# A change to a kernel

A Trainium2 kernel in raw Bass. Each change is traced through the code before it is run; then its result is given, and at the end why.

## The inputs

The reference program's inputs, by name, type and shape:

~~~text
x: float32 [4, 512, 512]
ctx_1024: float32 [4, 512, 256]
L0_attn_w_q: float32 [512, 512]
L0_attn_w_k: float32 [512, 512]
L0_attn_w_v: float32 [512, 512]
L0_attn_w_o: float32 [512, 512]
L0_xattn_in_proj_w: float32 [512, 256]
L0_xattn_conv_w: float32 [512, 4]
L0_xattn_conv_b: float32 [512]
L0_xattn_x_proj_w: float32 [48, 512]
L0_xattn_dt_proj_w: float32 [512, 16]
L0_xattn_dt_proj_b: float32 [512]
L0_xattn_A_log: float32 [512, 16]
L0_xattn_D: float32 [512]
L0_ffn_router_w: float32 [8, 512]
L0_ffn_w_gate: float32 [8, 352, 512]
L0_ffn_w_up: float32 [8, 352, 512]
L0_ffn_w_down: float32 [8, 512, 352]
~~~

## The kernel

This version passes the check below. Parts that the changes do not touch are left out, as marked.

~~~python
from contextlib import ExitStack
import concourse.bass as bass
from concourse import mybir
P = 128
NB, S, E = 4, 512, 512
KT = E // P
TOK = NB * S
TT = TOK // P
TB = S // P
HD, HG = 32, 4
NG = 4
NST = 16
DCX = 256
KC = DCX // P
DC = 4
# ... lines 16 to 20 left out
FK = 3
FL = FI - 2 * P
# ... lines 23 to 29 stand in the diff
KB = 1024
W_UP = 16.0
CHUNKS = 3 * NE
# ... lines 33 to 38 left out
I32 = mybir.dt.int32
# ... lines 40 to 59 left out
class Chain:
    def __init__(self, eng, sem):
        self.eng, self.sem, self.done, self.at, self.n, self.per = eng, sem, 0, 0, 0, None
    def turn(self, i, per):
        self.at, self.n, self.per = i * per + self.done, 0, per
# ... lines 65 to 67 left out
        self.at = self.done
    def mark(self, ins):
        ins.then_inc(self.sem, 1)
        self.n += 1
        if self.per is None:
            self.done, self.at, self.n = self.done + 1, self.done + 1, 0
        return self.at + self.n
    def link(self, ins):
        self.eng.wait_ge(self.sem, self.mark(ins))
def apart(eng, steps):
    eng.sem_inc(steps, 1)
def decoder_layer(nc, x, ctx_t, w_attn_t, in_w_t, ssm_par, xp_t, dt_w_t, router_t, wg_t, wu_t, wd_t,
                  k_square, k_sel, k_shift, k_head, k_route, out):
    x_tok = x.rearrange("b (t p) c -> b p t c", p=P)
    with ExitStack() as ctx:
        base = (nc.sbuf_base + 63) // 64 * 64
        def at(name, offset, shape, dt):
            return nc.alloc_sbuf_tensor_at(name, shape, dt, offset=base + int(offset))
        def psum(name, shape, dt):
            return ctx.enter_context(nc.psum_tensor(name, shape, dt))
        def sem(name):
            return ctx.enter_context(nc.semaphore(name))
        o = 0
        def take(name, shape, dt, size):
            nonlocal o
            t = at(name, o, shape, dt)
            o += size
            return t
# ... lines 96 to 124 left out
        w_stage = at("w_stage", 88 * KB, [P, 4, KT, E], F32)
        in_w = at("in_w", 126 * KB, [P, KC, E], F32)
        k_st = at("k_st", 126 * KB, [P, 2, HG, S], F16)
# ... lines 128 to 134 stand in the diff
        j_q = at("j_q", 136 * KB, [P, TB, E], BF16)
        j_qT = at("j_qT", 140 * KB, [P, KT, S], BF16)
        j_m = at("j_m", 144 * KB, [P, 2, E], F32)
        j_g = at("j_g", 144 * KB, [P, E], F32)
        xa = at("xa", 152 * KB, [P, TT, E], F32)
# ... lines 140 to 145 left out
        onesF = take("onesF", [P, P], F32, 512)
# ... lines 147 to 166 left out
        mx = take("mx", [P, TB, HG], F32, 64)
        mhl = take("mhl", [P, TB, 2 * HG], BF16, 64)
# ... lines 169 to 175 stand in the diff
        assert o <= 198 * KB + 256, o / KB
        xd = at("xd", 199 * KB, [XR, TOK], F32)
        j_n = at("j_n", 199 * KB, [P, 2, E], F32)
        j_nT = at("j_nT", 203 * KB, [P, 2, E], F32)
        c_sq = at("c_sq", 84 * KB, [P, 4, P], F32)
        c_shift = at("c_shift", 199 * KB, [P, HG, P], F32)
# ... lines 182 to 188 stand in the diff
        e_xT = at("e_xT", 140 * KB + 64, [P, 2, 2, E], F16)
        e_s = at("e_s", 144 * KB + 64, [P, 2, FI], F32)
# ... lines 191 to 197 stand in the diff
        lg = at("lg", 198 * KB + 256, [P, TT, NE], F32)
        o = ro
        pr = take("pr", [P, TT, NE], F32, 512)
        m16 = take("m16", [P, TT], F32, 64)
        z16 = take("z16", [P, TT], F32, 64)
        top8 = take("top8", [P, TT, 8], F32, 512)
        ix8 = take("ix8", [P, TT, 8], U32, 512)
        ixf = take("ixf", [P, 2, TT], F32, 128)
# ... lines 206 to 211 left out
        smat = take("smat", [P, TT, NE], F32, 512)
        sx = take("sx", [P, TT, NE], F32, 512)
# ... lines 214 to 224 stand in the diff
        c_route = at("c_route", 145 * KB, [P, TT * NE + NE * TT + TILES * NE], F32)
        cmp = at("cmp", 148 * KB, [P, TILES, NE], F32)
        of_e = at("of_e", 148 * KB, [P, TILES, NE + 1], F32)
# ... lines 228 to 230 left out
        tile_no = c_route[:, 2 * TT * NE:].rearrange("p (j e) -> p j e", e=NE)
        bank = [psum(f"bank{i}", [P, 512], F32) for i in range(8)]
        ps_misc, ps_sc, ps_o, ps_y, ps_du, ps_dA = bank[0], bank[1:3], [bank[0], bank[3]], bank[4], bank[5], bank[6:8]
# ... lines 234 to 246 stand in the diff
        f_stats, f_rstd, f_centred, f_quant, f_tr, f_trev, f_diag, f_row, f_rowev = map(
            sem, ("f_stats", "f_rstd", "f_centred", "f_quant", "f_tr", "f_trev", "f_diag", "f_row", "f_rowev"))
        f_in, f_inev, f_conv, f_silu, f_xd, f_xdev, f_tap = map(
            sem, ("f_in", "f_inev", "f_conv", "f_silu", "f_xd", "f_xdev", "f_tap"))
        d_rows = [sem("d_rows0"), sem("d_rows1")]
        d_B = [sem(f"d_B{s}") for s in range(NBB)]
        d_C = [sem(f"d_C{s}") for s in range(NCC)]
        dt_ps, dt_abs, dt_exp, dt_u1, dt_ln, dt_relu, dt_done, du_done = map(
            sem, ("dt_ps", "dt_abs", "dt_exp", "dt_u1", "dt_ln", "dt_relu", "dt_done", "du_done"))
        dA_done, dBu_pool, dBu_dve, dup_done, scan_done, hC_done, y_acc, y_ev, Du_done = map(
            sem, ("dA_done", "dBu_pool", "dBu_dve", "dup_done", "scan_done", "hC_done", "y_acc",
                  "y_ev", "Du_done"))
        q_ps, q_ev, k_ps, k_ev, v_ps, v_ev, s_ps, max_done, mhl_done, mT_ps, mT_ev = map(
            sem, ("q_ps", "q_ev", "k_ps", "k_ev", "v_ps", "v_ev", "s_ps", "max_done", "mhl_done",
                  "mT_ps", "mT_ev"))
        q_hi, q_lo, k_hi, k_lo, d_q, d_k = map(sem, ("q_hi", "q_lo", "k_hi", "k_lo", "d_q", "d_k"))
        d_parts, sp_steps = sem("d_parts"), sem("sp_steps")
        st_ps, exp_done, pv_done, o_ev, dtw_ev = map(sem, ("st_ps", "exp_done", "pv_done", "o_ev", "dtw_ev"))
        main_done = sem("main_done")
        d_jx, j_used, j_quant, j_tr, j_trev, j_proj, j_x1, j_stats, j_rstd, j_silu, j_zt, j_gate = map(
            sem, ("d_jx", "j_used", "j_quant", "j_tr", "j_trev", "j_proj", "j_x1", "j_stats", "j_rstd",
# ... lines 268 to 276 stand in the diff
        hi_done, w_split, e_hi, a_hi = map(sem, ("hi_done", "w_split", "e_hi", "a_hi"))
        e_tr, e_trev, e_g, e_silu, e_act, e_at, e_atev, e_d, e_dev = map(
            sem, ("e_tr", "e_trev", "e_g", "e_silu", "e_act", "e_at", "e_atev", "e_d", "e_dev"))
        vf_ones = sem("vf_ones")
        r_at, r_empty = sem("r_at"), sem("r_empty")
        id_done, y_home = sem("id_done"), sem("y_home")
        d_out = [sem(f"d_out{i}") for i in range(4)]
# ... lines 284 to 295 left out
        def _(sp):
            def load_w(w):
                sp.dma_start(w_stage[:, w], w_attn_t[w].rearrange("(k p) o -> p k o", p=P)).then_inc(d_w[w], 16)
            def load_x(b):
                sp.dma_start(xa[:, b * TB:(b + 1) * TB], x_tok[b]).then_inc(d_x[b], 16)
# ... lines 301 to 312 left out
            for w in range(1, 4):
                load_w(w)
# ... lines 315 to 323 stand in the diff
                sp.dma_start(Cs[n % NCC][:], bc_rows[b, NST + n:NST + n + 1].broadcast_to([P, S])).then_inc(d_C[n % NCC], 16)
            for b in range(NB):
# ... lines 326 to 337 left out
            def parts_out(to, staged):
                sp.dma_start(to, staged[:]).then_inc(d_parts, 16)
# ... lines 340 to 346 stand in the diff
            parts_out(k_parts, parts_b)
            sp.wait_ge(d_parts, 32)
# ... lines 349 to 380 left out
            with sp.Fori(0, TURNS - 1) as it:
                load_turn(it, False)
            load_turn(TURNS - 1, True)
            sp.wait_ge(main_done, 4)
            def load_wd(experts):
# ... lines 386 to 391 stand in the diff
                w, w_t, done = ((wg, wg_t, d_wg), (wu, wu_t, d_wu))[b // 2]
# ... lines 393 to 424 stand in the diff
            pool.sem_inc(hC_done, NCC)
            pool.sem_inc(dBu_pool, NPL)
# ... lines 427 to 432 left out
            def softplus_end(nx, par_, i, part):
# ... lines 434 to 441 left out
                elif part == 3:
                    pool.wait_ge(dt_ln, i)
                    own.link(nc.gpsimd.tensor_tensor(delta[:, par_], delta[:, par_], sp_ab[:], ALU.add))
                    pool.sem_inc(dt_done, 1)
# ... lines 446 to 483 left out
            pool.sem_inc(main_done, 1)
# ... lines 485 to 487 left out
            def rstd_2(b):
                pool.wait_ge(j_stats2, b + 1)
                nc.gpsimd.tensor_tensor(rs2[:, bass.ts(b, TB)], vare[:], halfs[:], ALU.pow).then_inc(j_rstd2, 1)
            rstd_1(0)
            with pool.Fori(0, NB - 1) as b:
# ... lines 493 to 509 stand in the diff
                        pool.wait_ge(d_ey[half], 16 * j)
                    if j and half:
                        pool.sem_inc(y_home, 1)
                    pool.indirect_dma_start(out=out_h, out_offset=bass.IndirectOffsetOnAxis(ap=ids[:, half, j:j + 1], axis=0),
# ... lines 514 to 522 stand in the diff
            own = Chain(act, act_own)
            for free, count in ((exp_done, 1), (y_ev, 1), (f_trev, 2), (f_rowev, 1), (f_inev, 2),
                                (f_xdev, 1), (f_silu, 2), (j_trev, 2), (j_ntev, 2)):
                act.sem_inc(free, count)
            def magnitudes(w):
                act.wait_ge(d_w[w], 16)
                own.link(nc.scalar.activation(f_junk[:], w_stage[:, w], ACT.Abs, accum_out=wstat[:, 0, w:w + 1]))
                act.sem_inc(wabs_done, 1)
            magnitudes(0)
            def take_in(b, g):
                act.wait_ge(f_in, b * NG + g + 1)
                nc.scalar.activation(f_xp[:, g, DC - 1:], bank[3 + g % 2][:], ACT.Copy).then_inc(f_inev, 1)
            def first_tap(b, g):
                act.wait_ge(f_inev, b * NG + g + 3)
                act.wait_ge(f_silu, b * NG + g + 1)
                nc.scalar.activation(f_cv[:, g % 2], f_xp[:, g, 0:S], ACT.Identity, bias=par[:, g, DC:DC + 1],
                                     scale=par[:, g, 0:1]).then_inc(f_tap, 1)
# ... lines 540 to 542 left out
            def take_xd(b):
                act.wait_ge(f_xd, b + 1)
                nc.scalar.activation(xd[:, bass.ts(b, S)], bank[5][0:XR, :], ACT.Copy).then_inc(f_xdev, 1)
            def front(b, before):
# ... lines 547 to 551 left out
                for t in range(TB):
                    nc.scalar.activation(f_xc[:, t], xa[:, b * TB + t], ACT.Identity,
                                         bias=nmean[:, t:t + 1]).then_inc(f_centred, 1)
# ... lines 555 to 566 left out
                for t in range(TB):
                    act.wait_ge(f_tr, b * TB + t + 1)
                    nc.scalar.activation(xqT[:, :, bass.ds(b * S + t * P, P)],
                                         bank[t % 2].bitcast(BF16)[:, 0:E].rearrange("p (k c) -> p k c", k=KT),
                                         ACT.Copy).then_inc(f_trev, 1)
# ... lines 572 to 574 left out
                nc.scalar.activation(scale_row[:, bass.ts(b, S)], bank[2][:], ACT.Copy).then_inc(f_rowev, 1)
# ... lines 576 to 581 left out
            def softplus_mid(g, i, to, part):
                if part == 0:
                    act.wait_ge(dt_ps, i)
                    nc.scalar.activation(du[:, to], ps_misc[:], ACT.Relu, bias=par[:, g, dtb:dtb + 1]).then_inc(dt_relu, 1)
                    nc.scalar.activation(sp_ab[:], ps_misc[:], ACT.Abs, bias=par[:, g, dtb:dtb + 1]).then_inc(dt_abs, 1)
                elif part == 1:
                    act.wait_ge(dt_abs, i)
                    nc.scalar.activation(sp_ex[:], sp_ab[:], ACT.Exp, scale=-1.0).then_inc(dt_exp, 1)
                elif part == 2:
                    act.wait_ge(dt_exp, i)
                    nc.scalar.activation(sp_u1[:], sp_ex[:], ACT.Copy, bias=1.0).then_inc(dt_u1, 1)
# ... lines 593 to 597 left out
            own.link(nc.scalar.activation(negA[:], par[:, :, DC + 3:], ACT.Exp))
            own.link(nc.scalar.activation(negA[:], negA[:], ACT.Copy, scale=-1.0))
# ... lines 600 to 606 stand in the diff
            act.wait_ge(k_ev, 1)
            nc.scalar.activation(parts_b[:, 0], pT[:, 1], ACT.Copy).then_inc(k_hi, 1)
            nc.scalar.activation(dt_wc[:], dt_w[:, P:2 * P], ACT.Copy).then_inc(dtw_ev, 1)
            act.wait_ge(dt_done, 1)
            for n in range(2):
                nc.scalar.activation(ps_dA[n][:], delta[:, 0], ACT.Exp, scale=negA[:, 0, n:n + 1]).then_inc(dA_done, 1)
            act.wait_ge(du_done, 1)
            act.wait_ge(f_xdev, NB + 1)
            nc.scalar.activation(ps_du[:], du[:, 0], ACT.Copy).then_inc(dup_done, 1)
            def y_home(it):
                act.wait_ge(y_acc, it * NST + NST + NHC)
                apart(act, act_steps)
                nc.scalar.activation(uy[:, it], ps_y[:], ACT.Copy).then_inc(y_ev, 1)
            def turn(it, first):
                b, g = it // NG, it % NG
                for n in range(NST):
# ... lines 623 to 627 left out
                    nc.scalar.activation(ps_dA[(n + 2) % NDA][:], delta[:, nx % 2], ACT.Exp,
                                         scale=negA[:, nx % NG, (n + 2) % NST:(n + 2) % NST + 1]).then_inc(dA_done, 1)
                    if n == DT_STEP:
                        act.wait_ge(pv_done, it * 16 + NPT)
                        apart(act, act_steps)
                        nc.scalar.activation(pT[:, 2], uy[:, it], ACT.Identity,
                                             scale=par[:, g, DC + 2:DC + 3]).then_inc(Du_done, 1)
# ... lines 635 to 638 left out
                    if n == NST - 2:
# ... lines 640 to 642 left out
                        nc.scalar.activation(ps_du[:], du[:, (it + 1) % 2], ACT.Copy).then_inc(dup_done, 1)
                    if n == Q_STEP + 1:
# ... lines 645 to 647 left out
                        nc.scalar.activation(parts[:, 0], pT[:, 0], ACT.Copy).then_inc(q_hi, 1)
# ... lines 649 to 652 left out
                    if n == MT_STEP:
# ... lines 654 to 657 left out
                        for t in range(TB):
                            ins = nc.scalar.activation(vf[:, t, :, 0:HD],
# ... lines 660 to 687 left out
            def gate(b, t):
                nc.scalar.activation(j_z[:, t], xa[:, b * TB + t], ACT.Silu, bias=nmean[:, t:t + 1],
                                     scale=rstd[:, t:t + 1]).then_inc(j_silu, 1)
            def norm(b):
                act.wait_ge(j_nm2, b * 2 + 2)
                def norm_back(t):
                    act.wait_ge(j_nt, b * TB + t + 3)
                    nc.scalar.activation(j_nT[:, t % 2], bank[5 + t % 2][:], ACT.Copy).then_inc(j_ntev, 1)
                for t in range(TB):
                    act.wait_ge(j_nt, b * TB + t + 1)
                    nc.scalar.activation(j_n[:, t % 2], xa[:, b * TB + t], ACT.Identity,
                                         bias=nm2[:, bass.ds(b * TB + t, 1)],
                                         scale=rs2[:, bass.ds(b * TB + t, 1)]).then_inc(j_norm, 1)
# ... lines 701 to 705 left out
            with act.Fori(0, NB - 1) as b:
                act.wait_ge(j_nm2, b * 2 + 1)
# ... lines 708 to 713 left out
            def high_part(c):
                e = c % NE
                if c == 0:
                    act.wait_ge(d_wg, 16 * NE)
                elif c == NE:
                    act.wait_ge(d_wu, 16 * NE)
                if c >= 2:
                    act.wait_ge(w_split, c if c == 2 * NE else c - 1)
                if c < 2 * NE:
                    w, w16 = ((wg, wg16), (wu, wu16))[c // NE]
                    nc.scalar.activation(w16[:, e, 0], w[:, e], ACT.Copy, scale=W_UP).then_inc(hi_done, 1)
                else:
                    act.wait_ge(d_wd[e > 1], 64 if e < 2 else 32 * (NE - 2))
                    nc.scalar.activation(wd16[:, e, 0, 0:FK - 1], wd[:, e, 0:FK - 1], ACT.Copy, scale=W_UP)
                    nc.scalar.activation(wd16[0:FL, e, 0, FK - 1], wd[0:FL, e, FK - 1], ACT.Copy, scale=W_UP).then_inc(hi_done, 1)
            act.wait_ge(j_nm2, NB * 2 - 1)
# ... lines 730 to 732 left out
            high_part(0)
            high_part(1)
            norm(NB - 1)
            high_part(2)
# ... lines 737 to 751 stand in the diff
                nc.scalar.activation(e_xT[:, c, 0], bank[0][:], ACT.Copy).then_inc(e_hi, 1)
            def act_high(j, c):
                act.wait_ge(e_at, j + 3)
                act.wait_ge(e_d, j + 1)
                nc.scalar.activation(e_aT[:, c, 0].rearrange("p f c -> p (f c)"), bank[5][:, 0:FK * P], ACT.Copy).then_inc(a_hi, 1)
            def silu(j, c):
# ... lines 758 to 772 stand in the diff
            act_high(LAST - 1, 1)
            silu(LAST, 0)
            act_high(LAST, 0)
        @block.tensor
        def _(pe):
            mm = nc.tensor.matmul
            for free, count in ((y_acc, NHC), (pv_done, NPT), (j_zt, 1), (j_nt, 2), (e_tr, 2),
                                (e_g, 2), (e_at, 2), (e_d, 2)):
                pe.sem_inc(free, count)
            pe.wait_ge(consts, 3)
            pe.wait_ge(wabs_done, 1)
            mm(bank[6][:, 0:1], onesF[:], wstat[:, 0, 0:1], start=True, stop=True).then_inc(wsum_done, 1)
# ... lines 785 to 998 left out
            pe.wait_ge(r_mask, 1)
            mm(bank[0][:, 0:TT * NE], triB[:], ohB[:].rearrange("p t e -> p (t e)"), start=True, stop=True)
            mm(bank[1][:, 0:TT * NE], onesB[:], ohB[:].rearrange("p t e -> p (t e)"),
               start=True, stop=True).then_inc(r_rank, 1)
            pe.wait_ge(r_at, 1)
# ... lines 1004 to 1013 stand in the diff
                last.then_inc(e_tr, 1)
# ... lines 1015 to 1042 left out
            pe.wait_ge(w_split, CHUNKS)
            gate_up(0, 0, expert(0))
            pe.wait_ge(w_split, CHUNKS + 1)
# ... lines 1046 to 1061 left out
        def _(dve):
            own = Chain(dve, dve_own)
            v = nc.vector
            for free, count in ((scan_done, NDB), (dBu_dve, NDV), (o_ev, 2), (j_x1, 2), (j_gate, 1), (j_used, 1),
                                (j_lgev, 1), (e_trev, 1), (e_act, 2), (e_atev, 1), (e_dev, 2)):
                dve.sem_inc(free, count)
            own.link(v.memset(f_xp[:, :, 0:DC - 1], 0.0))
# ... lines 1069 to 1076 stand in the diff
            v.tensor_copy(maskK[:], c_sq[:, 2])
            v.tensor_copy(triB[:], c_sq[:, 3])
            v.tensor_copy(shift[:], c_shift[:]).then_inc(consts, 1)
            def ternary(ws, sums, w_0):
                r = slice(w_0, w_0 + ws)
                own.link(v.tensor_scalar(wstat[:, 1, r], sums, 1.0 / (E * E), 1e-5, ALU.mult, ALU.max))
                own.link(v.reciprocal(wstat[:, 2, r], wstat[:, 1, r]))
                for w in range(w_0, w_0 + ws):
                    own.link(v.tensor_scalar(w_stage[:, w], w_stage[:, w], wstat[:, 2, w:w + 1], 1.0, ALU.mult, ALU.min))
                    own.link(v.tensor_scalar(w_stage[:, w], w_stage[:, w], -1.0, ROUND, ALU.max, ALU.add))
                    v.tensor_scalar(wT[:, w], w_stage[:, w], ROUND, None, ALU.subtract).then_inc(wt_done, 1)
            def stats_x(b):
                for t in range(TB):
                    own.mark(v.bn_stats(bn6[:, t], xa[:, b * TB + t]))
                dve.wait_ge(dve_own, own.at + own.n)
# ... lines 1092 to 1094 left out
                dve.wait_ge(dve_own, own.at + own.n)
                own.mark(v.tensor_scalar(nmean[:], mv[:, :, 0], -1.0, None, ALU.mult))
                v.tensor_scalar(vare[:], mv[:, :, 1], EPS, None, ALU.add).then_inc(f_stats, 1)
            def quantise_x(b):
# ... lines 1099 to 1106 left out
                for t in range(TB):
                    own.link(v.tensor_scalar(f_xm[:, t], f_xc[:, t], qs[:, t:t + 1], ROUND, ALU.mult, ALU.add))
                    v.tensor_scalar(f_xq[:, t], f_xm[:, t], ROUND, 127.0, ALU.subtract, ALU.min).then_inc(f_quant, 1)
# ... lines 1110 to 1112 left out
            def convolve(b, g):
                dve.wait_ge(f_tap, b * NG + g + 1)
                for j in range(1, DC):
                    ins = v.scalar_tensor_tensor(out=f_cv[:, g % 2], in0=f_xp[:, g, j:j + S], scalar=par[:, g, j:j + 1],
# ... lines 1117 to 1302 left out
            dve.wait_ge(d_route, 16)
            own.link(v.tensor_reduce(m16[:], lg[:], AX, ALU.max))
            v.tensor_tensor(pr[:], lg[:], over_e(m16), ALU.subtract).then_inc(r_c, 1)
            dve.wait_ge(r_exp, 1)
# ... lines 1307 to 1311 left out
            dve.wait_ge(dve_own, own.at)
            for t in range(TT):
                own.mark(v.max_index(ix8[:, t], top8[:, t], pr[:, t]))
            dve.wait_ge(dve_own, own.at)
            own.link(v.tensor_tensor(z16[:], top8[:, :, 0], top8[:, :, 1], ALU.add))
            own.link(v.tensor_scalar(z16[:], z16[:], 1e-20, None, ALU.add))
            own.link(v.reciprocal(m16[:], z16[:]))
            for j in range(2):
                own.mark(v.tensor_tensor(meta[:, :, WEIGHT - E + j], top8[:, :, j], m16[:], ALU.mult))
# ... lines 1321 to 1326 stand in the diff
                                          cnt[:].rearrange("p e t -> p (e t)"), 0.0, ALU.mult, ALU.add))
            own.mark(v.tensor_tensor(cnt[:], incl[:], cnt[:], ALU.subtract))
            own.mark(v.memset(ones8[:], 1.0))
            own.link(v.tensor_scalar(nt[:, 0], incl[:, :, TT - 1], 1.0 / P, 127.0 / 256, ALU.mult, ALU.add))
            own.link(v.tensor_scalar(nt[:, 1], nt[:, 0], ROUND, None, ALU.add))
            own.link(v.tensor_scalar(nt[:, 0], nt[:, 1], ROUND, None, ALU.subtract))
            own.link(v.tensor_tensor_scan(nt[:, 2], ones8[:], nt[:, 0], 0.0, ALU.mult, ALU.add))
            own.link(v.tensor_tensor(nt[:, 3], nt[:, 2], nt[:, 0], ALU.subtract))
            own.link(v.tensor_scalar(nt[:, 3], nt[:, 3], float(P), None, ALU.mult))
            own.link(v.tensor_tensor(smat[:], bank[0][:, 0:TT * NE].rearrange("p (t e) -> p t e", e=NE),
                                     cnt[:].rearrange("p e t -> p t e"), ALU.add))
            own.link(v.tensor_tensor(smat[:], smat[:], nt[:, 3:4].broadcast_to([P, TT, NE]), ALU.add))
# ... lines 1339 to 1361 stand in the diff
            v.tensor_tensor(at_slot[:], iota_p[:, None, :].broadcast_to([P, NE, P]),
                            pos[:, 0, :, None].broadcast_to([P, NE, P]), ALU.is_equal).then_inc(r_at, 1)
            split_weights(2)
            own.mark(v.tensor_tensor(of_e[:], tef[:, :, None].broadcast_to([P, TILES, NE + 1]),
                                     iota_p[:, None, 0:NE + 1].broadcast_to([P, TILES, NE + 1]), ALU.is_equal))
            own.mark(v.tensor_copy(empty_e[:, NE:NE + 1], pad_p[:]))
            dve.wait_ge(r_empty, 1)
# ... lines 1369 to 1375 stand in the diff
            v.memset(e_a[:, :, FI:], 0.0).then_inc(w_split, 1)
# ... lines 1377 to 1398 stand in the diff
                v.scalar_tensor_tensor(out=e_a[:, c, 0:FI], in0=bank[3 + c][:, 0:FI], scalar=1 / W_UP, in1=e_s[:, c],
                                       op0=ALU.mult, op1=ALU.mult).then_inc(e_act, 1)
            def act_low(j, c):
                dve.wait_ge(a_hi, j + 1)
                v.tensor_tensor(e_aT[:, c, 1].rearrange("p f c -> p (f c)"), bank[5][:, 0:FK * P],
                                e_aT[:, c, 0].rearrange("p f c -> p (f c)"), ALU.subtract).then_inc(e_atev, 1)
            def rows_out(j, c, half):
# ... lines 1406 to 1431 stand in the diff
                rows_out(j - 1, (j - 1) % 2, (j - 1) // 2)
            act_low(LAST, 0)
            rows_out(LAST, 0, LAST // 2)
# ... lines 1435 to 1477 left out
~~~

## The check

Each version is built for the chip and then run in the instruction-level simulator with its race detector on. The run must end, and the outputs must be finite and agree with the reference within bounds. A version can fail by a data race, a semaphore race, a deadlock, NaN or inf, wrong values, a read of memory that it has not written, or a refusal by the build. The simulator fills memory that was never written with NaN and refuses most reads of bytes that still belong to an earlier tile.

## Change 1, to the kernel above

~~~diff
--- before.py
+++ after.py
@@ -23,7 +23,7 @@
 TILES = (2 * TOK) // P + NE - 1
 LAST = TILES - 1
 EW = E + 6
-TOKEN, EMPTY, SECOND, WEIGHT = E, E + 2, E + 3, E + 4
+MEAN, DEV, EXPERT, WEIGHT = E, E + 1, E + 2, E + 4
 EH = E // 2
 EPS = 1e-5
 ROUND = 1.5 * 2.0**23
@@ -128,7 +128,6 @@
         xp_w = at("xp_w", 130 * KB, [P, NG, XR], F32)
         dt_w = at("dt_w", 134 * KB, [XR, E], F32)
         parts = at("parts", 86 * KB, [P, 2, S], F16)
-        zeros = at("zeros", 131.75 * KB, [P, EW], F32)
         j_z = at("j_z", 120 * KB, [P, TB, E], F32)
         j_x = at("j_x", 128 * KB, [P, TB, E], F32)
         wT = at("wT", 136 * KB, [P, 4, KT, E], BF16)
@@ -169,7 +168,6 @@
         rden = take("rden", [P, HG, TB], F32, 64)
         nm2 = take("nm2", [P, TT], F32, 64)
         rs2 = take("rs2", [P, TT], F32, 64)
-        slot = take("slot", [P, 2, TT], I32, 128)
         tile_e = take("tile_e", [P, TILES], I32, 192)
         pad_p = take("pad_p", [P, 1], F32, 32)
         rw = take("rw", [P, KT, NE], F32, 128)
@@ -182,7 +180,15 @@
         wg = at("wg", 8.25 * KB, [P, NE, KT, FI], F32)
         wu = at("wu", 52.25 * KB, [P, NE, KT, FI], F32)
         wd = at("wd", 97 * KB, [P, NE, FK, E], F32)
-        e_x = at("e_x", 136 * KB, [P, 2, EW], F32)
+        e_x = at("e_x", 168 * KB, [P, 2, EW], F32)
+        is_slot = at("is_slot", 152 * KB, [P, 2, TT, P], BF16)
+        is_tile = at("is_tile", 160 * KB, [P, 2, TT, 2, TILES], BF16)
+        tok = at("tok", 165 * KB, [P, 2, TILES], F32)
+        gid = at("gid", 165 * KB + 512, [P, TILES], I32)
+        tile_1 = at("tile_1", 165 * KB + 768, [P, TILES], F32)
+        w_part = at("w_part", 166 * KB, [P, 2, 2], F32)
+        w_tile = at("w_tile", 166 * KB + 64, [P, TILES], F32)
+        slq = at("slq", 166 * KB + 256, [P, 3, 2, TT], F32)
         wg16 = at("wg16", 0, [P, NE, 2, KT, FI], F16)
         wu16 = at("wu16", 44 * KB, [P, NE, 2, KT, FI], F16)
         wd16 = at("wd16", 88 * KB, [P, NE, 2, FK, E], F16)
@@ -191,7 +197,6 @@
         e_a = at("e_a", 147 * KB, [P, 2, FK * P], F32)
         e_aT = at("e_aT", 199 * KB, [P, 2, 2, FK, P], F16)
         e_y = at("e_y", 202 * KB, [P, 2, E], F32)
-        j_n4 = at("j_n4", 198 * KB + 768, [P, 4, EW], F32)
         ids = at("ids", 206 * KB + 896, [P, 2, TILES], I32)
         tile_f = at("tile_f", 207 * KB + 320, [P, TILES], F32)
         ro = 186 * KB + 256
@@ -214,11 +219,10 @@
         slf = take("slf", [P, 2, TT], F32, 128)
         tef = take("tef", [P, TILES], F32, 192)
         meta = take("meta", [P, TT, EW - E], F32, 384)
-        w_tile = take("w_tile", [P, TILES], F32, 192)
-        w_part = take("w_part", [P, 2, 2], F32, 32)
         iota_p = take("iota_p", [P, P], F32, 512)
         pos = take("pos", [P, 3, NE], F32, 96)
         pad_b = take("pad_b", [P, 1], BF16, 32)
+        pad_1 = take("pad_1", [P, 1], F32, 32)
         empty_e = take("empty_e", [P, NE + 1], F32, 64)
         empty_t = take("empty_t", [P, TILES], F32, 192)
         assert o <= 194 * KB + 256, o / KB
@@ -234,13 +238,13 @@
         ps_k, ps_v, ps_max = bank[1], bank[3], bank[1:3]
         ps_z = bank[4:7]
         bc_rows = nc.dram_tensor("bc_rows", (NB, NBC, S), F32, kind="Internal").ap()
-        slots_x = nc.dram_tensor("slots_x", (TILES * P, EW), F32, kind="Internal").ap()
+        x_rows = nc.dram_tensor("x_rows", (TOK, EW), F32, kind="Internal").ap()
         q_parts, k_parts = (nc.dram_tensor(n, (P, 2, S), F16, kind="Internal").ap() for n in ("q_parts", "k_parts"))
         d_const, d_ssm, d_ctx = sem("d_const"), sem("d_ssm"), [sem("d_ctx0"), sem("d_ctx1")]
         d_w = [sem(f"d_w{i}") for i in range(4)]
         d_x = [sem(f"d_x{i}") for i in range(NB)]
-        d_zero, d_route = sem("d_zero"), sem("d_route")
-        consts, zeroed = sem("consts"), sem("zeroed")
+        d_route, d_xr = sem("d_route"), sem("d_xr")
+        consts = sem("consts")
         wabs_done, wsum_done, wt_done = sem("wabs_done"), sem("wsum_done"), sem("wt_done")
         dve_steps, act_steps, pool_steps = sem("dve_steps"), sem("act_steps"), sem("pool_steps")
         dve_own, act_own, pool_own = sem("dve_own"), sem("act_own"), sem("pool_own")
@@ -268,9 +272,10 @@
                   "j_silu", "j_zt", "j_gate"))
         j_stats2, j_rstd2, j_nm2, j_norm, j_nt, j_ntev, j_lg, j_lgev = map(
             sem, ("j_stats2", "j_rstd2", "j_nm2", "j_norm", "j_nt", "j_ntev", "j_lg", "j_lgev"))
-        r_c, r_exp, r_mask, r_rank, r_slots, r_norm = map(
-            sem, ("r_c", "r_exp", "r_mask", "r_rank", "r_slots", "r_norm"))
-        sc_done = [sem(f"sc_done{i}") for i in range(4)]
+        r_c, r_exp, r_mask, r_rank, r_slots, r_meta = map(
+            sem, ("r_c", "r_exp", "r_mask", "r_rank", "r_slots", "r_meta"))
+        r_is, r_tok, r_ids = sem("r_is"), sem("r_tok"), sem("r_ids")
+        e_nx = sem("e_nx")
         d_wg, d_wu, d_wd = sem("d_wg"), sem("d_wu"), [sem("d_wd0"), sem("d_wd1")]
         d_ex = [sem("d_ex0"), sem("d_ex1")]
         d_ey = [sem("d_ey0"), sem("d_ey1")]
@@ -315,9 +320,6 @@
             for b in range(1, NB):
                 load_x(b)
                 load_ctx(b)
-            sp.wait_ge(zeroed, 2)
-            sp.dma_start(slots_x.rearrange("(t p) c -> p t c", p=P),
-                         zeros[:, None, :].broadcast_to([P, TILES, EW])).then_inc(d_zero, 16)
             def load_B(n, b):
                 sp.dma_start(Bs[n % NBB][:], bc_rows[b, n:n + 1].broadcast_to([P, S])).then_inc(d_B[n % NBB], 16)
             def load_C(n, b):
@@ -340,7 +342,6 @@
             def stack(to, which, staged, done):
                 for r, part in enumerate(which):
                     sp.dma_start(to[r * HD:(r + 1) * HD], staged[:, part].rearrange("(h d) t -> d h t", d=HD)).then_inc(done, 16)
-            sp.wait_ge(d_zero, 16)
             sp.wait_ge(q_lo, 1)
             parts_out(q_parts, parts)
             sp.wait_ge(k_lo, 1)
@@ -386,6 +387,12 @@
                 for e in experts:
                     sp.dma_start(wd[:, e, 0:FK - 1], wd_t[e, 0:(FK - 1) * P].rearrange("(f p) o -> p f o", p=P)).then_inc(d_wd[e > 1], 16)
                     sp.dma_start(wd[0:FL, e, FK - 1], wd_t[e, (FK - 1) * P:FI]).then_inc(d_wd[e > 1], 16)
+            def rows_kept(b):
+                sp.wait_ge(j_nm2, 2 * b + 2)
+                rows = slice(b * S, (b + 1) * S)
+                sp.dma_start(x_rows[rows].rearrange("(t p) c -> p t c", p=P)[:, :, 0:E],
+                             xa[:, b * TB:(b + 1) * TB]).then_inc(d_xr, 16)
+                sp.dma_start(out[rows].rearrange("(t p) c -> p t c", p=P), xa[:, b * TB:(b + 1) * TB]).then_inc(d_out[b], 16)
             for b in range(NB):
                 sp.wait_ge(j_used, b + 1)
                 sp.dma_start(j_x[:], x_tok[b]).then_inc(d_jx, 16)
@@ -393,32 +400,19 @@
                 half = slice(b % 2 * NE // 2, (b % 2 + 1) * NE // 2)
                 for e in range(half.start, half.stop):
                     sp.dma_start(w[:, e], w_t[e].rearrange("(k p) i -> p k i", p=P)).then_inc(done, 16)
-            sp.wait_ge(j_nm2, 2 * (NB - 1))
+                if b:
+                    rows_kept(b - 1)
             load_wd([0, 1])
-            sp.wait_ge(j_nm2, 2 * NB)
+            rows_kept(NB - 1)
             sp.dma_start(c_route[:], k_route).then_inc(d_route, 16)
             load_wd(range(2, NE))
-            for b in range(NB):
-                sp.dma_start(out[b * S:(b + 1) * S].rearrange("(t p) c -> p t c", p=P),
-                             xa[:, b * TB:(b + 1) * TB]).then_inc(d_out[b], 16)
-            sp.wait_ge(w_split, CHUNKS)
-            for c in range(4):
-                sp.wait_ge(sc_done[c], 8 * TT)
-            slots_xt = slots_x.rearrange("(t p) c -> t p c", p=P)
-            with sp.Fori(0, TILES // 2) as i:
-                for c in range(2):
-                    sp.wait_ge(e_tr, i * 2 + c + 1)
-                    sp.wait_ge(id_done, i * 2 + c + 1)
-                    sp.dma_start(e_x[:, c], slots_xt[i * 2 + c]).then_inc(d_ex[c], 16)
-            sp.wait_ge(e_tr, LAST + 1)
-            sp.wait_ge(id_done, LAST + 1)
-            sp.dma_start(e_x[:, 0], slots_xt[LAST]).then_inc(d_ex[0], 16)
+            sp.wait_ge(r_meta, 1)
+            sp.dma_start(x_rows.rearrange("(t p) c -> p t c", p=P)[:, :, E:EW], meta[:]).then_inc(d_xr, 16)
             for c in range(2):
                 sp.wait_ge(d_ey[c], 16 * TILES)
         @block.gpsimd
         def _(pool):
             own = Chain(pool, pool_own)
-            nc.gpsimd.memset(zeros[:, 0:E], 0.0).then_inc(zeroed, 1)
             nc.gpsimd.memset(onesF[:], 1.0).then_inc(consts, 1)
             nc.gpsimd.memset(onesB[:], 1.0).then_inc(consts, 1)
             own.link(nc.gpsimd.memset(halfs[:], -0.5))
@@ -493,17 +487,17 @@
                 rstd_2(b)
                 rstd_1(b + 1)
             rstd_2(NB - 1)
-            pool.wait_ge(r_slots, 1)
-            pool.wait_ge(d_zero, 16)
-            for t in range(TT):
-                pool.wait_ge(r_norm, t + 1)
-                for j in range(2):
-                    pool.indirect_dma_start(
-                        out=slots_x, out_offset=bass.IndirectOffsetOnAxis(ap=slot[:, j, t:t + 1], axis=0),
-                        in_=j_n4[:, t % 4], in_offset=None).then_inc(sc_done[t % 4], 16)
+            for b in range(NB):
+                pool.wait_ge(d_out[b], 16)
+            pool.wait_ge(d_xr, 16 * NB)
+            def rows_in(j):
+                if j >= 2:
+                    pool.wait_ge(e_tr, j + 1)
+                    pool.wait_ge(id_done, j - 1)
+                pool.indirect_dma_start(out=e_x[:, j % 2], out_offset=None, in_=x_rows,
+                                        in_offset=bass.IndirectOffsetOnAxis(ap=gid[:, j:j + 1], axis=0)).then_inc(d_ex[j % 2], 16)
             out_h = out.rearrange("t (h c) -> (t h) c", h=2)
             def rows_home(j):
-                pool.wait_ge(id_done, j + 3)
                 pool.wait_ge(e_dev, j + 3)
                 for half in range(2):
                     if j:
@@ -514,9 +508,13 @@
                                             in_=e_y[:, j % 2, half * EH:(half + 1) * EH], in_offset=None,
                                             compute_op=ALU.add).then_inc(d_ey[half], 16)
             pool.sem_inc(y_home, 2)
-            for b in range(NB):
-                pool.wait_ge(d_out[b], 16)
+            pool.wait_ge(r_ids, 1)
+            pool.wait_ge(d_xr, 16 * NB + 16)
+            for j in range(4):
+                rows_in(j)
             for j in range(TILES):
+                if 4 <= j + 4 < TILES:
+                    rows_in(j + 4)
                 rows_home(j)
         @block.scalar
         def _(act):
@@ -600,7 +598,6 @@
             for part in range(4):
                 softplus_mid(0, 1, 0, part)
             take_xd(NB - 1)
-            act.wait_ge(d_zero, 16)
             act.wait_ge(vf_ones, 1)
             act.wait_ge(q_ev, 1)
             nc.scalar.activation(parts[:, 0], pT[:, 0], ACT.Copy).then_inc(q_hi, 1)
@@ -737,15 +734,12 @@
             high_part(3)
             act.wait_ge(r_c, 1)
             nc.scalar.activation(pr[:], pr[:], ACT.Exp).then_inc(r_exp, 1)
-            act.wait_ge(r_slots, 1)
-            for t in range(TT):
-                if t >= 4:
-                    act.wait_ge(sc_done[t % 4], 32 * (t // 4))
-                nc.scalar.activation(j_n4[:, t % 4, E:EW], meta[:, t], ACT.Copy)
-                nc.scalar.activation(j_n4[:, t % 4, 0:E], xa[:, t], ACT.Identity, bias=nm2[:, t:t + 1],
-                                     scale=rs2[:, t:t + 1]).then_inc(r_norm, 1)
-                for c in ([4 + t + t // 4, 5 + t + t // 4] if t % 4 == 3 else [4 + t + t // 4]):
-                    high_part(c)
+            for c in range(4, CHUNKS):
+                high_part(c)
+            def normed(j, c, half):
+                act.wait_ge(d_ex[c], half * 16 + 16)
+                nc.scalar.activation(e_x[:, c, 0:E], e_x[:, c, 0:E], ACT.Identity, bias=e_x[:, c, MEAN:MEAN + 1],
+                                     scale=e_x[:, c, DEV:DEV + 1]).then_inc(e_nx, 1)
             def transposed(j, c):
                 act.wait_ge(e_tr, j + 3)
                 act.wait_ge(e_g, j + 1)
@@ -758,15 +752,19 @@
                 act.wait_ge(e_g, j + 3)
                 act.wait_ge(e_act, j + 1)
                 nc.scalar.activation(e_s[:, c], bank[1 + c][:, 0:FI], ACT.Silu, scale=1 / W_UP).then_inc(e_silu, 1)
+            normed(0, 0, 0)
+            normed(1, 1, 0)
             transposed(0, 0)
             transposed(1, 1)
             silu(0, 0)
+            normed(2, 0, 1)
             with act.Fori(0, TILES // 2 - 1) as i:
                 for c in range(2):
                     j = i * 2 + c + 1
                     transposed(j + 1, c)
                     act_high(j - 1, c)
                     silu(j, 1 - c)
+                    normed(j + 2, 1 - c, i + 1 + c)
             transposed(LAST, 0)
             act_high(LAST - 2, 0)
             silu(LAST - 1, 1)
@@ -1004,10 +1002,16 @@
             for e in range(NE):
                 last = mm(bank[7][:, e:e + 1], at_slot[:, e], pad_b[:], start=True, stop=True)
             last.then_inc(r_empty, 1)
+            pe.wait_ge(r_is, 1)
+            for j in range(2):
+                for t in range(TT):
+                    last = mm(bank[2][:, 0:2 * TILES], is_slot[:, j, t], is_tile[:, j, t].rearrange("p a q -> p (a q)"),
+                              start=j == 0 and t == 0, stop=j == 1 and t == TT - 1)
+            last.then_inc(r_tok, 1)
             def expert(j):
                 return pe.value_load(tile_e[0:1, bass.ds(j, 1)], min_val=0, max_val=NE - 1)
             def rows_t(j, c, half):
-                pe.wait_ge(d_ex[c], half * 16 + 16)
+                pe.wait_ge(e_nx, j + 1)
                 pe.wait_ge(e_trev, j + 1)
                 for k in range(KT):
                     last = nc.tensor.transpose(bank[0][:, k * P:(k + 1) * P], e_x[:, c, k * P:(k + 1) * P], identF[:])
@@ -1069,8 +1073,6 @@
             dve.wait_ge(d_const, 48)
             own.link(v.tensor_reduce(clip[:, 0:1], c_sq[:, 3], AX, ALU.add))
             own.link(v.tensor_scalar(pad_p[:], clip[:, 0:1], -1.0, P - 1.0, ALU.mult, ALU.add))
-            own.link(v.memset(zeros[:, E:EW], 0.0))
-            v.memset(zeros[:, TOKEN + 1:EMPTY + 1], 1.0).then_inc(zeroed, 1)
             v.tensor_copy(identF[:], c_sq[:, 0])
             v.tensor_copy(identB[:], c_sq[:, 0])
             v.tensor_copy(maskQ[:], c_sq[:, 1])
@@ -1321,6 +1323,12 @@
                 own.link(v.tensor_copy(ixf[:, j], ix8[:, :, j]))
                 own.link(v.tensor_tensor(oh[:, j], iota_e, over_e(ixf[:, j]), ALU.is_equal))
             v.tensor_tensor(ohB[:], oh[:, 0], oh[:, 1], ALU.add).then_inc(r_mask, 1)
+            own.mark(v.tensor_copy(meta[:, :, MEAN - E], nm2[:]))
+            own.mark(v.tensor_copy(meta[:, :, DEV - E], rs2[:]))
+            for j in range(2):
+                own.mark(v.tensor_scalar(meta[:, :, EXPERT - E + j], ixf[:, j], 1.0, None, ALU.add))
+            own.link(v.tensor_tensor_scan(iota_p[:], onesF[:], onesF[:], -1.0, ALU.mult, ALU.add))
+            dve.sem_inc(r_meta, 1)
             dve.wait_ge(r_rank, 1)
             own.link(v.tensor_copy(cnt[:], bank[1][:, 0:TT * NE].rearrange("p (t e) -> p e t", e=NE)))
             own.link(v.tensor_tensor_scan(incl[:].rearrange("p e t -> p (e t)"), c_route[:, TT * NE:2 * TT * NE],
@@ -1339,23 +1347,38 @@
             for j in range(2):
                 own.link(v.tensor_tensor(sx[:], smat[:], oh[:, j], ALU.mult))
                 own.link(v.tensor_reduce(slf[:, j], sx[:], AX, ALU.add))
-            own.mark(v.tensor_copy(slot[:], slf[:]))
+            sq, sm, su = slq[:, 0], slq[:, 1], slq[:, 2]
+            for b in range(NB):
+                dve.wait_ge(d_out[b], 16)
+            dve.wait_ge(d_xr, 16 * NB)
+            own.link(v.tensor_scalar(su, slf[:], 1.0 / P, -127.0 / 256, ALU.mult, ALU.add))
+            own.link(v.tensor_scalar(sm, su, ROUND, None, ALU.add))
+            own.link(v.tensor_scalar(sq, sm, ROUND, None, ALU.subtract))
+            own.link(v.scalar_tensor_tensor(out=sm, in0=sq, scalar=-float(P), in1=slf[:], op0=ALU.mult, op1=ALU.add))
+            for j in range(2):
+                own.mark(v.tensor_tensor(is_tile[:, j, :, 0], slq[:, 0, j, :, None].broadcast_to([P, TT, TILES]),
+                                         iota_p[:, None, 0:TILES].broadcast_to([P, TT, TILES]), ALU.is_equal))
+            for j in range(2):
+                own.mark(v.tensor_tensor(is_slot[:, j], iota_p[:, None, :].broadcast_to([P, TT, P]),
+                                         slq[:, 1, j, :, None].broadcast_to([P, TT, P]), ALU.is_equal))
+            own.link(v.tensor_scalar(pad_1[:], pad_p[:], 1.0, None, ALU.add))
+            for j in range(2):
+                own.mark(v.tensor_tensor(is_tile[:, j, :, 1], is_tile[:, j, :, 0],
+                                         iota_p[:, 0:TT, None].broadcast_to([P, TT, TILES]), ALU.mult))
+            dve.wait_ge(dve_own, own.at)
+            for j in range(2):
+                own.mark(v.tensor_scalar(is_tile[:, j, :, 0], is_tile[:, j, :, 0], pad_1[:, 0:1], None, ALU.mult))
+            dve.wait_ge(dve_own, own.at)
+            dve.sem_inc(r_is, 1)
             own.link(v.tensor_tensor(cmp[:], tile_no, nt[:, 2:3].broadcast_to([P, TILES, NE]), ALU.is_ge))
             own.link(v.tensor_reduce(tef[:], cmp[:], AX, ALU.add))
             own.link(v.tensor_scalar(tile_f[:], tef[:], float(NE - 1), None, ALU.min))
-            own.mark(v.tensor_copy(meta[:, :, SECOND - E], ixf[:, 1]))
-            own.mark(v.memset(meta[:, :, EMPTY - E], 0.0))
-            own.link(v.tensor_scalar(z16[:], tile_no[:, 0:TT, 0], float(P), pad_p[:, 0:1], ALU.mult, ALU.add))
-            for half in range(2):
-                own.mark(v.tensor_scalar(meta[:, :, half], z16[:], 2.0, float(half), ALU.mult, ALU.add))
-            dve.wait_ge(dve_own, own.at)
             v.tensor_copy(tile_e[:], tile_f[:]).then_inc(r_slots, 1)
             per_e = incl[:, :, TT - 1]
             own.mark(v.scalar_tensor_tensor(out=pos[:, 0], in0=ohB[:, 0], scalar=-4.0 * P, in1=bank[0][:, 0:NE],
                                             op0=ALU.mult, op1=ALU.add))
             own.mark(v.scalar_tensor_tensor(out=pos[:, 1], in0=nt[:, 0], scalar=-float(P), in1=per_e, op0=ALU.mult, op1=ALU.add))
-            own.link(v.tensor_tensor_scan(iota_p[:], onesF[:], onesF[:], -1.0, ALU.mult, ALU.add))
-            own.mark(v.tensor_copy(pad_b[:], pad_p[:]))
+            own.link(v.tensor_copy(pad_b[:], pad_p[:]))
             own.link(v.scalar_tensor_tensor(out=pos[:, 2], in0=per_e, scalar=float(P), in1=pos[:, 0], op0=ALU.is_lt, op1=ALU.mult))
             own.link(v.tensor_tensor(pos[:, 1], pos[:, 1], pos[:, 2], ALU.subtract))
             own.link(v.tensor_scalar(pos[:, 0], pos[:, 1], pad_p[:, 0:1], float(P), ALU.add, ALU.add))
@@ -1369,7 +1392,19 @@
             own.link(v.tensor_copy(empty_e[:, 0:NE], bank[7][:, 0:NE]))
             own.link(v.tensor_tensor(of_e[:], of_e[:], empty_e[:, None, :].broadcast_to([P, TILES, NE + 1]), ALU.mult))
             own.link(v.tensor_reduce(empty_t[:], of_e[:], AX, ALU.add))
-            own.link(v.tensor_scalar(empty_t[:], empty_t[:], 2.0, None, ALU.mult))
+            dve.wait_ge(r_tok, 1)
+            own.mark(v.tensor_copy(tok[:], bank[2][:, 0:2 * TILES].rearrange("p (a q) -> p a q", a=2)))
+            own.mark(v.tensor_scalar(tile_1[:], tile_f[:], 1.0, None, ALU.add))
+            own.link(v.tensor_scalar(empty_t[:], empty_t[:], 1.0, None, ALU.add))
+            own.mark(v.scalar_tensor_tensor(out=tile_1[:], in0=tok[:, 0], scalar=0.0, in1=tile_1[:], op0=ALU.not_equal, op1=ALU.mult))
+            own.mark(v.scalar_tensor_tensor(out=empty_t[:], in0=tok[:, 0], scalar=0.0, in1=empty_t[:], op0=ALU.is_equal, op1=ALU.mult))
+            own.link(v.scalar_tensor_tensor(out=tok[:, 1], in0=tok[:, 1], scalar=float(P), in1=tok[:, 0], op0=ALU.mult, op1=ALU.add))
+            own.link(v.scalar_tensor_tensor(out=tok[:, 0], in0=tok[:, 1], scalar=-1.0, in1=empty_t[:], op0=ALU.add, op1=ALU.add))
+            own.mark(v.tensor_copy(gid[:], tok[:, 0]))
+            for half in range(2):
+                own.mark(v.tensor_scalar(ids[:, half], tok[:, 0], 2.0, float(half), ALU.mult, ALU.add))
+            dve.wait_ge(dve_own, own.at)
+            dve.sem_inc(r_ids, 1)
             split_weights(3)
             for c in range(4, CHUNKS):
                 split_weights(c)
@@ -1377,22 +1412,17 @@
             def low_part(j, c):
                 dve.wait_ge(e_hi, j + 1)
                 v.tensor_tensor(e_xT[:, c, 1], bank[0][:], e_xT[:, c, 0], ALU.subtract).then_inc(e_trev, 1)
-            def row_ids(j, c):
-                second, e = e_x[:, c, SECOND:SECOND + 1], tile_f[:, bass.ds(j, 1)]
+            def weigh(j, c):
+                e = tile_1[:, bass.ds(j, 1)]
                 apart(dve, dve_steps)
-                own.mark(v.scalar_tensor_tensor(out=w_part[:, c, 0:1], in0=second, scalar=e, in1=e_x[:, c, WEIGHT:WEIGHT + 1],
-                                                op0=ALU.not_equal, op1=ALU.mult))
-                own.mark(v.scalar_tensor_tensor(out=w_part[:, c, 1:2], in0=second, scalar=e, in1=e_x[:, c, WEIGHT + 1:EW],
-                                                op0=ALU.is_equal, op1=ALU.mult))
+                for k in range(2):
+                    ins = v.scalar_tensor_tensor(out=w_part[:, c, k:k + 1], in0=e_x[:, c, EXPERT + k:EXPERT + k + 1], scalar=e,
+                                                 in1=e_x[:, c, WEIGHT + k:WEIGHT + k + 1], op0=ALU.is_equal, op1=ALU.mult)
+                    own.mark(ins)
                 dve.wait_ge(dve_own, own.at + own.n)
+                dve.sem_inc(id_done, 1)
                 apart(dve, dve_steps)
                 own.mark(v.tensor_tensor(w_tile[:, bass.ds(j, 1)], w_part[:, c, 0:1], w_part[:, c, 1:2], ALU.add))
-                apart(dve, dve_steps)
-                for half in range(2):
-                    ins = v.scalar_tensor_tensor(out=ids[:, half, bass.ds(j, 1)], in0=e_x[:, c, EMPTY:EMPTY + 1],
-                                                 scalar=empty_t[:, bass.ds(j, 1)],
-                                                 in1=e_x[:, c, TOKEN + half:TOKEN + half + 1], op0=ALU.mult, op1=ALU.add)
-                ins.then_inc(id_done, 1)
             def act(j, c):
                 dve.wait_ge(e_silu, j + 1)
                 dve.wait_ge(e_at, j + 1)
@@ -1406,26 +1436,23 @@
                 dve.wait_ge(e_d, j + 3)
                 dve.wait_ge(y_home, j + 1)
                 v.tensor_scalar(e_y[:, c], bank[6 + c][:], 1 / W_UP, w_tile[:, bass.ds(j, 1)], ALU.mult, ALU.mult).then_inc(e_dev, 1)
-            for c in range(4):
-                dve.wait_ge(sc_done[c], 8 * TT)
-            dve.sem_inc(id_done, 2)
             low_part(0, 0)
-            row_ids(0, 0)
+            weigh(0, 0)
             low_part(1, 1)
-            row_ids(1, 1)
+            weigh(1, 1)
             act(0, 0)
             with dve.Fori(0, TILES // 2 - 1) as i:
                 own.turn(i, 6)
                 for c in range(2):
                     j = i * 2 + c + 1
                     low_part(j + 1, c)
-                    row_ids(j + 1, c)
+                    weigh(j + 1, c)
                     act_low(j - 1, c)
                     act(j, 1 - c)
                     rows_out(j - 1, c, i)
             own.ended(TILES // 2 - 1)
             low_part(LAST, 0)
-            row_ids(LAST, 0)
+            weigh(LAST, 0)
             for j in (LAST - 1, LAST):
                 act_low(j - 1, (j - 1) % 2)
                 act(j, j % 2)
~~~

### Trace

1. Diff in order.
- Constants: MEAN 512, DEV 513, EXPERT 514–515, WEIGHT 516–517; `zeros`, `slot`, `j_n4` go.
- `e_x` moves from 136 KB to 168 KB; `is_slot`, `is_tile`, `tok`, `gid`, `tile_1`, `w_part`, `w_tile`, `slq` are placed at 152–167 KB; `pad_1` is added.
- `slots_x` becomes `x_rows`; `d_zero`, `zeroed`, `sc_done`, `r_norm` go; `d_xr`, `r_meta`, `r_is`, `r_tok`, `r_ids`, `e_nx` come.
- SP: zero fill and its waits go; `rows_kept(b)` copies `xa` to `x_rows` and `out`; the `wait_ge(w_split, CHUNKS)` and the `e_x` loads go; `meta` is written to `x_rows`.
- Pool: the scatter becomes the gather `rows_in`, run ahead of `rows_home`.
- ACT: the `d_zero` wait goes; the chunks run straight; `normed` works in place on `e_x`.
- PE: one-hot matmuls into bank 2; `rows_t` waits `e_nx`.
- DVE: early `meta` and `iota_p`, one-hots, ids; `weigh` replaces `row_ids`.

2. Sizes. `CHUNKS = 3 * NE`; the removed schedule ended at chunk 5+15+3 = 23, so NE = 8, TILES = 39, LAST = 38, TT = 16. `wg` to `wu` is 44 KB = 128·FI bytes, so FI = 352. `xa` is 32 KB: 152–184 KB. `is_slot` is 8192 bytes (152–160 KB), `is_tile` 4992 bytes from 160 KB, `e_x` 4144 bytes from 168 KB. Except `pad_1`, all new names lie over `xa` and not over each other.

3. Are engine accesses of `xa` over when DVE writes `is_slot`? The last ACT reads, in `norm`, feed PE transposes and the logits in `lg`, which DVE reduces first. That is a chain. The DMA reads need `d_out` and `d_xr`.

4. `d_out[b]` has one DMA each, so 16 is the full count. `d_xr` has five: `rows_kept(0..3)` give 64, and `sp.dma_start(x_rows...[:, :, E:EW], meta[:]).then_inc(d_xr, 16)` makes 80. The DVE order is `dve.sem_inc(r_meta, 1)`, then rank work, then `dve.wait_ge(d_xr, 16 * NB)`. So before it waits for 64, DVE itself has released the DMA that supplies the fifth 16.

5. Does SP hold the `meta` DMA until the rows have landed? Before it stands only `sp.wait_ge(r_meta, 1)`; no SP line waits on `d_xr`. Thus 64 can be three row copies plus `meta`, or partial counts of several. The Trainium skill's DMA page says completion is not FIFO per issuing engine, and that two DMAs in flight sharing one semaphore can let a wait pass before the earlier one has fully landed. SP queue order does not close this.

6. Which bytes hang on it? With the wait met early, a `rows_kept` copy may still read `xa[:, 0:4]` at 152–160 KB while DVE writes `is_slot`; the `d_out` waits cover only the other copy. Pool repeats `pool.wait_ge(d_xr, 16 * NB)`, also unordered with `meta`; its later 80 is the full count and sound. This is a semaphore race on a wait that different increments can meet.

7. The removed `sp.wait_ge(w_split, CHUNKS)`: what else did it order? `wd` is 8·3·512·4 = 48 KB, 97–145 KB; expert 7 lies at 139–145 KB. `e_xT` starts at 140 KB + 64. `high_part(23)` waits only `w_split` 22, then ACT runs `normed(0)`, `normed(1)`, `transposed(0, 0)`, which waits `e_tr` 3 and `e_g` 1 (preset 2).

8. PE's `rows_t(0)` waits `e_nx` 1 and `e_trev` 1 (preset 1). The printed `pe.wait_ge(w_split, CHUNKS)` stands directly before `gate_up(0, 0, expert(0))`, whose input needs `rows_t(0)` and `transposed(0)` first. So the `e_xT[:, 0, 0]` write has no printed order with DVE's `split_weights(23)`, which takes the low part of `wd[:, 7]`; its body is left out. Previously the `e_x` load waited for all 24 splits. That is a second fault, a data race, later in the run.

9. Gather slots. `rows_in(2)` waits `e_tr` 3 and `id_done` 1: tile 0 transposed and weighed. `rows_in(20)` waits 21 and 19, which are tile 18's. `rows_in(38)` waits 39 and 37, tile 36's. DVE increments `id_done` after its own wait on both `w_part` products, so the reads are finished.

10. `normed` counts: `normed(2, 0, 1)` waits 32; in the loop, i=0, c=0 gives `normed(3, 1, 1)` at 32; i=17, c=1 gives `normed(38, 0, 19)` at 320 = 20 tiles of slot 0. Each later gather into a slot is gated by the consumer, so `d_ex` has no two DMAs in flight.

11. Is there a cycle with Pool? Before `rows_home(j)` it needs weigh(j+2), which DVE reaches after `rows_out(j-1)`, needing `y_home` ≥ j. `rows_home(j-1)` has left j+1. No cycle. `own.turn(i, 6)`: `weigh` marks three, twice per trip, six.

12. Values. `pad_1` is p+1 ≤ 128, exact in bf16; `tok` gives p+1 and t, so 128t+p. An empty slot has `tile_1` 0 against experts of at least 1, hence weight 0. Bank 2 takes 78 fp32 columns, and its DVE copy waits `r_tok`. `rows_kept(2)` waits `j_nm2` 6, the old value before `load_wd([0, 1])`.

13. Weighing. Two faults stand: the partial wait on `d_xr`, and the lost `w_split` guard on `e_xT` over `wd`. The first is met earlier, in routing, before `r_ids` releases any gather; its increments are unordered with the wait on every schedule. The forecast is a semaphore race, with a data race as the nearest alternative should the detector accept same-queue increments.

Verdict before the run: it fails with a semaphore race (chance of passing: 4 in 100).

### Result

The version failed with a data race.

~~~text
RaceCondition: Single-core race (core 0)
WRITE(e_xT_149) without proper synchronization with prior op READ(wd_136) which is DVE instruction #1379, but this WRITE is only synchronized with DVE instructions through #1376.
Prior Instruction I-6730 : DVE TensorScalarPtr wait:S[w_split]>=23 out=[dt.float16@wd16_148_set+23040:[[24576, 128], [1, 1024]]] in=[dt.float32@wd_136_set+10752:[[12288, 128], [1, 1024]], 16, dt.float16@wd16_148_set+21504:[[24576, 128], [1, 1024]]] op0=AluOpType.mult reverse0=False op1=AluOpType.subtract reverse1=False apply_transpose=False is_tensor_scalar_addr=False is_scalar_tensor_tensor=True is_tensor_tensor_scan=False negate_second_output=False 
Current Instruction I-2865 : ACT Activation wait:S[e_g]>=1 out=[dt.float16@e_xT_149_set:[[2048, 128], [1, 512]]] in=[dt.float32@bank0_set:[[512, 128], [1, 512]], 0, 1, 0] func=ActivationFunctionType.Copy  update:S[e_hi]++1
~~~

## Trying a fix

Step 8 found it: ACT I-2865 writes e_xT[:, 0, 0], while DVE #1379, I-6730, reads the last expert's wd; the write is ordered only through #1376. ACT needs w_split at CHUNKS before either e_xT slot. Steps 4 to 6's shared d_xr count is mended too.

~~~diff
--- before.py
+++ after.py
@@ -408,4 +408,5 @@
             load_wd(range(2, NE))
             sp.wait_ge(r_meta, 1)
+            sp.wait_ge(d_xr, 16 * NB)
             sp.dma_start(x_rows.rearrange("(t p) c -> p t c", p=P)[:, :, E:EW], meta[:]).then_inc(d_xr, 16)
             for c in range(2):
@@ -755,4 +756,5 @@
             normed(0, 0, 0)
             normed(1, 1, 0)
+            act.wait_ge(w_split, CHUNKS)
             transposed(0, 0)
             transposed(1, 1)
~~~

At w_split 24 every split has read wd, so both e_xT slots are free; the increment to 25 follows on DVE. The meta increment now follows all 64 counted ones. Neither wait closes a cycle: the splits need only ACT's finished high parts, and the row copies need nothing later from SP. The remaining risk is a hidden race or wrong value in the gather loop, whose left-out PE order could matter. Chance of passing: 77 in 100.

The patched version passed the check.

The run confirms both waits together (not run on a chip). The first cures the reported fault but gives up overlap of ACT's first `e_xT` copies with the last splits. No run tested the `d_xr` wait alone; it gives up overlap of the `meta` write with the row copies. "need only ACT's finished high parts" is false: DVE also waits `r_empty` and `r_tok` before those splits, whose body is left out and guessed at.

## Why change 1 failed

Accesses of two engines to memory placed twice are ordered only by semaphores. The latest wait of ACT on the splits stood in `high_part(23)`: `act.wait_ge(w_split, c if c == 2 * NE else c - 1)`, that is 22. Before the change, SP's `sp.wait_ge(w_split, CHUNKS)` held the `e_x` loads and so, through `d_ex` and `e_tr`, the `e_xT` writes.

A chip could be harmed: the Trainium skill's architecture page says engines run in parallel and unsynchronised access to the same memory is a real hazard.

The trace in hindsight. Steps 7 and 8 found the reported pair correctly. Step 13 ranked it below the `d_xr` wait, taken from steps 4–6; that ranking was wrong.

Step 6 says "the `d_out` waits cover only the other copy". That is probably false. `rows_kept` issues the `x_rows` copy before the `out` copy, and both have 128 partitions outermost, so likely use all 16 engines. The Trainium skill's DMA page says each engine's increment lands only after every earlier write from that engine, across its queues. All 16 on `d_out[b]` therefore imply the earlier row copy has landed, and DVE and Pool both wait on `d_out`. The row copies' own 64 increments on `d_xr` land before those of `d_out` in the same way, so after the `d_out` waits the case of step 5, three row copies plus `meta` or partial counts, cannot arise at this wait, though this rests on that split. On the same ground the end of step 5, that SP queue order does not close this, and the "Two faults stand" and "on every schedule" of step 13 do not hold for the bytes of `xa`: they leave out the `d_out` waits.

The failing run reported no semaphore race. The patched version orders the `meta` write after the full 64, so its pass does not show whether that wait was needed.

To carry over. When a semaphore wait is removed, list every later access that it ordered, directly or through other semaphores, and that conflicts with the waited-for work, and find what now orders each one. Before calling a shared DMA count a fault, check whether another awaited DMA on the same engines already implies the landing.
